# A change to a kernel

A Trainium2 kernel in raw Bass. Each change is traced through the code before it is run; then its result is given, and at the end why.

## The inputs

From the reference program:

~~~python
kernel_name = 'mk_seq_postln_d1_jaxref_r8_f053d9'
~~~

The reference program's inputs, by name, type and shape:

~~~text
L0_attn_q: float32 [4, 512, 128]
L0_attn_Wq: float32 [128, 128]
L0_attn_Wk: float32 [128, 128]
L0_attn_Wv: float32 [128, 128]
L0_attn_Wo: float32 [128, 128]
L0_attn_bo: float32 [128]
L0_ffn_Wqkv: float32 [6, 128, 3072]
L0_ffn_q_scale: float32 [6, 64]
L0_ffn_k_scale: float32 [6, 64]
L0_ffn_Wo: float32 [6, 1024, 128]
L0_ffn_ln_g: float32 [6, 128]
L0_ffn_ln_b: float32 [6, 128]
L0_ffn_W1: float32 [6, 128, 682]
L0_ffn_b1: float32 [6, 682]
L0_ffn_W2: float32 [6, 341, 128]
L0_ffn_b2: float32 [6, 128]
~~~

## The kernel

This version passes the check below. Parts that the changes do not touch are left out, as marked.

~~~python
from contextlib import ExitStack
import numpy as np
import concourse.bass as bass
from concourse import mybir
F32 = mybir.dt.float32
BF16 = mybir.dt.bfloat16
F16 = mybir.dt.float16
U16 = mybir.dt.uint16
ALU = mybir.AluOpType
ACT = mybir.ActivationFunctionType
AX = mybir.AxisListType
P = 128
B, L, C = 4, 512, 128
TPB = L // P
TPL = B * TPB
LN_EPS = 1e-5
XW = L + 8
# ... lines 18 to 23 left out
HEADS, DH = 16, 64
INNER = HEADS * DH
PAIRS = HEADS // 2
WIN = 32
WPT = P // WIN
FF = int(C * 4 * 2 / 3)
FCH = -(-FF // P)
BIAS = 2 * FF + FCH * P
FFN_COLS = BIAS + 2 * FCH + 3
STAGED = 3
GH = 4
# ... lines 35 to 42 stand in the diff
    with ExitStack() as ctx:
        def sb(name, shape, dt=F32):
            return ctx.enter_context(nc.sbuf_tensor(name, shape, dt))
        def sem(name):
            return ctx.enter_context(nc.semaphore(name))
        w_sb = sb("a_w", [P, 3 * C])
        wo_sb = sb("a_wo", [P, C])
        bo_sb = sb("a_bo", [P, C])
        relu_sb = sb("a_relu", [P, 2, P], F16)
        slope_sb = sb("a_slope", [P, AH, 2, P], F16)
        qT = sb("a_qT", [AROWS, AH, L], BF16)
# ... lines 54 to 66 left out
        prob = sb("a_prob", [P, 2, 4, L])
        oT = sb("a_oT", [P, L])
        rden = sb("a_rden", [P, TPB, 4])
# ... lines 70 to 72 left out
        stats = sb("a_stats", [P, TPB, 6])
        mv = sb("a_mv", [P, TPB, 2])
        rstd = sb("a_rstd", [P, TPB])
        x1 = sb("a_x1", [P, TPB, P])
# ... lines 77 to 80 left out
        loaded, boot, k_zero, step_ok = sem("a_loaded"), sem("a_boot"), sem("a_k_zero"), sem("a_step_ok")
        xT_mm, xT_ok, qkv_mm, qkv_ok, v_ok, split_ok, cut_ok, chain = map(
            sem, ["a_xT_mm", "a_xT_ok", "a_qkv_mm", "a_qkv_ok", "a_v_ok", "a_split_ok", "a_cut_ok", "a_chain"])
        turnq_mm, turnk_mm, qT_ok, kT_ok, p1_mm, max_ok, m_ok, m_mm, mT_ok, mrow_ok = map(
            sem, ["a_turnq_mm", "a_turnk_mm", "a_qT_ok", "a_kT_ok", "a_p1_mm", "a_max_ok", "a_m_ok", "a_m_mm",
                  "a_mT_ok", "a_mrow_ok"])
        sT_mm, exp_ok, o_mm, oT_ok, back_mm, rden_ok, o_ok, oc_mm, oc_ok, y_mm = map(
            sem, ["a_sT_mm", "a_exp_ok", "a_o_mm", "a_oT_ok", "a_back_mm", "a_rden_ok", "a_o_ok", "a_oc_mm", "a_oc_ok",
                  "a_y_mm"])
        sum_ok, res_ok, bn_ok, mv_ok, eps_ok, rstd_ok, x1_ok, x1T_mm, xw_ok = map(
            sem, ["a_sum_ok", "a_res_ok", "a_bn_ok", "a_mv_ok", "a_eps_ok", "a_rstd_ok", "a_x1_ok", "a_x1T_mm",
# ... lines 92 to 155 left out
            def scores(b, g, j, half):
                if j == 0 and half == 0:
                    pe.wait_ge(mrow_ok, (b * 4 + g + 1) * 48)
                u = 8 * g + 2 * j + half
                upto(pe, exp_ok, b, 32, u - 1)
                for n in range(2):
                    h = 4 * g + 2 * half + n
                    out = sT_bank[:, 2 * half + n, :]
                    pe.matmul(out, kT[:, h, j * P:(j + 1) * P], qT[:, h, :], start=True, stop=True)
                    for piece in range(SLOPE_PARTS[h]):
                        last = pe.matmul(out[:, j * P:(j + 1) * P], relu_sb[:, 1, :], slope_sb[:, h, piece, :],
                                         start=False, stop=True, skip_group_check=True)
                last.then_inc(sT_mm, 1)
# ... lines 169 to 186 left out
            def project(b):
                if b:
                    pe.wait_ge(xT_ok, b)
                for t in range(TPB):
                    last = pe.matmul(misc[:, t, :], x1_tok[:, b * TPB + t, :], ident[:], start=True, stop=True,
                                     is_transpose=True)
                last.then_inc(xT_mm, 1)
                pe.wait_ge(xT_ok, b + 1)
                if b:
                    pe.wait_ge(qkv_ok, 2 * b)
                for t in range(TPB):
                    last = pe.matmul(sT_bank[:, t, 0:3 * C], xT[:, b % 2, t, :], w_sb[:], start=True, stop=True)
                last.then_inc(qkv_mm, 1)
# ... lines 200 to 218 left out
            def project_out(b):
                upto(pe, oc_ok, b, 1, 1)
                for t in range(TPB):
                    last = pe.matmul(misc[:, t, :], ocT[:, t, :], wo_sb[:], start=True, stop=True)
                last.then_inc(y_mm, 1)
# ... lines 224 to 286 left out
            def copy(out, in_):
                return act.activation(out, in_, ACT.Copy)
# ... lines 289 to 495 left out
    to = wv_in[:, k].rearrange("p (q a d) -> p a q d", a=2, d=DH)[:, a]
    at = 2 * INNER + a * (INNER // 2)
    return to, wqkv[layer][:, at:at + INNER // 2].rearrange("p (q d) -> p q d", d=DH)
def fold_values(nc, wqkv, wo, wv_in, wo_in, loaded, wvo, ident):
    with ExitStack() as ctx:
# ... lines 501 to 503 left out
        turn_mm, wvT_ok, fold_mm, even_ok, odd_ok = (
            ctx.enter_context(nc.semaphore(n)) for n in ("v_turn_mm", "wvT_ok", "fold_mm", "wvo_even_ok", "wvo_odd_ok"))
# ... lines 506 to 516 left out
            def turn(l):
                pe.wait_ge(loaded[l % STAGED], 48 * (l // STAGED + 1))
                if l:
                    pe.wait_ge(wvT_ok, l)
                for p in range(PAIRS):
                    last = pe.matmul(turned[:, p, :], wv_in[:, l % STAGED, p * P:(p + 1) * P], ident[:], start=True, stop=True, is_transpose=True)
                last.then_inc(turn_mm, 1)
# ... lines 524 to 553 left out
def projection_block(wqk, wqkv, layer, part, half):
    to = wqk[:, layer % 2, part, half, :].rearrange("p (h d) -> p h d", d=DH // 2)
    columns = wqkv[layer][:, part * INNER:(part + 1) * INNER].rearrange("p (h g d) -> p g h d", g=2, d=DH // 2)
    return to, columns[:, half]
def local_layers(nc, args, state, held):
    (wqkv, ffn, qk_scales, rot_base, masks) = args
    x_shift, ident, halfneg, eps = state
    (wqk_sb, wvo, ffn_sb), (qk_loaded, ffn_loaded) = held
    with ExitStack() as ctx:
        def sb(name, shape, dt=F32):
            return ctx.enter_context(nc.sbuf_tensor(name, shape, dt))
        def ps(name, shape):
            return ctx.enter_context(nc.psum_tensor(name, shape, F32))
        def sem(name):
            return ctx.enter_context(nc.semaphore(name))
        w1_sb, w2_sb = ffn_sb[:, 0:2 * FF], ffn_sb[:, 2 * FF:2 * FF + FCH * P]
        b_lin, b_gate = (ffn_sb[:, BIAS + FCH * k:BIAS + FCH * (k + 1)] for k in range(2))
        b2_sb, ln_g, ln_b = (ffn_sb[:, BIAS + 2 * FCH + k:BIAS + 2 * FCH + k + 1] for k in range(3))
        scale_sb = sb("scale_sb", [P, 4, DEPTH])
        rot_sb = sb("rot_sb", [P, 4, L])
        mask_sb = sb("mask_sb", [P, 8, 2 * WIN])
        tiny = sb("tiny", [P, 1])
        same_head = sb("same_head", [P, P])
        pick_head = sb("pick_head", [P, GH])
        sq = sb("sq", [P, 2, L])
        sumk = sb("sumk", [P, L])
        sumq = sb("sumq", [P, L])
        rk = sb("rk", [P, L])
        rq = sb("rq", [P, 2, TPB * GH])
        rq8 = sb("rq8", [P, 2, TPB * GH])
        pk = sb("pk", [P, 4, L])
# ... lines 585 to 600 stand in the diff
        mv = sb("mv", [P, TPB, 2])
        rstd = sb("rstd", [P, TPB])
        xn = sb("xn", [P, TPB, P])
        xnT = sb("xnT", [P, L])
        hid = sb("hid", [P, FCH, L])
        bank_a = ps("bank_a", [P, 2, L])
        bank_z = ps("bank_z", [P, WPT, L])
        bank_y = ps("bank_y", [P, L])
        bank_f = ps("bank_f", [P, L])
# ... lines 610 to 623 stand in the diff
        kpad_in, qpair_in, prev_in = sem("kpad_in"), sem("qpair_in"), sem("prev_in")
        def after(eng, s, n, each=1):
            if n >= 0:
                eng.wait_ge(s, (n + 1) * each)
        def quarter(n):
            return 0 <= n < QUARTERS
        def unit_at(s, stage):
            u, left = divmod(s - LAG_FF - stage, GROUPS)
            return u if left == 0 and 0 <= u < UNITS else None
        def rows_at(s):
            u, left = divmod(s - 1, GROUPS)
            return u if left == 0 and 0 <= u < UNITS else None
        def layer_of(u):
            return u // B
        def cols(u, lo=0, hi=P, shift=0):
            at = (u % B) * XW + shift
            return x_shift[lo:hi, at:at + L]
        def tile_cols(u, t):
            at = (u % B) * XW + t * P
            return x_shift[:, at:at + P]
        block = ctx.enter_context(nc.Block())
        @block.sync
        def _(sp):
            for hh in range(GH):
                for part in range(2):
                    for half in range(2):
                        at = 2 * part * DH + half * (DH // 2)
                        sp.dma_start(scale_sb[32 * hh:32 * hh + 32, 2 * part + half, :],
                                     qk_scales.rearrange("a (l n) -> (a n) l", l=DEPTH)[at:at + DH // 2], allow_slow_non_contiguous=True
                                     ).then_inc(const_in, 16)
            sp.dma_start(rot_sb[:], rot_base).then_inc(const_in, 16)
            sp.dma_start(mask_sb[:], masks).then_inc(const_in, 16)
            def load_projection(layer):
                for part in range(2):
                    for half in range(2):
                        sp.dma_start(*projection_block(wqk_sb, wqkv, layer, part, half)).then_inc(qk_loaded, 16)
            def step(s):
# ... lines 661 to 679 stand in the diff
                    after(sp, xk_ok, u)
                    after(sp, z_mm, 4 * (u - 2) + 3)
                    sp.dma_start(xk_prev[WIN:P, u % 2], xk_own[0:P - WIN, u % 2]).then_inc(prev_in, 16)
                    sp.dma_start(xk_prev[0:WIN, u % 2, 1:TPB], xk_own[P - WIN:P, u % 2, 0:TPB - 1]).then_inc(prev_in, 16)
                layer, left = divmod(s, 16)
# ... lines 685 to 691 stand in the diff
            sp.wait_ge(prev_zero, 1)
            sp.wait_ge(kpad_zero, 1)
            for s in range(STEPS_ALL):
                step(s)
        @block.tensor
        def _(pe):
            def project(n, part, mm):
                u, g = divmod(n, GROUPS)
                for half in range(2):
                    last = pe.matmul(bank_a[:, half, :],
                                     wqk_sb[:, layer_of(u) % 2, part, half, g * P:(g + 1) * P], cols(u),
                                     start=True, stop=True)
                last.then_inc(mm, 1)
            def weigh_rows(n):
                u = n // GROUPS
                for t in range(TPB):
                    for c, rows in enumerate((xk_prev, xk_own)):
                        for w in range(WPT):
                            at = slice(WIN * w, WIN * w + WIN)
                            last = pe.matmul(bank_z[:, w, t * P:(t + 1) * P], rows[at, u % 2, t, :],
# ... lines 712 to 726 stand in the diff
                        for w in range(WPT):
# ... lines 728 to 735 stand in the diff
                n = min(P, FF - j * P)
                return pe.matmul(out[0:n, :], w1_sb[:, half * FF + j * P:half * FF + j * P + n], xnT[:],
                                 start=True, stop=True)
            def turn(out, tiles, mm):
                for t in range(TPB):
                    last = pe.matmul(out[:, t * P:(t + 1) * P], tiles(t), ident[:], start=True, stop=True,
# ... lines 742 to 749 stand in the diff
                    after(pe, sqq_ok, n - 1)
# ... lines 751 to 840 stand in the diff
        @block.scalar
# ... lines 842 to 909 stand in the diff
                step(s)
# ... lines 911 to 923 stand in the diff
                    after(pool, sumk_mm, n - 1)
                    pool.tensor_tensor(sumk[:], sq[:, 0, :], sq[:, 1, :], ALU.add).then_inc(sumk_ok, 1)
# ... lines 926 to 940 stand in the diff
                    pool.tensor_tensor(qfin[:, 1, :], pq[:, 2, :], pq[:, 3, :], ALU.add).then_inc(qfin_ok, 1)
            pool.memset(tiny[:], 1e-37)
            pool.memset(same_head[:], 0.0)
            pool.memset(pick_head[:], 0.0)
            pool.memset(xk_prev[:].rearrange("p a t c -> p (a t c)"), 0.0).then_inc(prev_zero, 1)
            pool.wait_ge(prev_zero, 1)
            for hh in range(GH):
                pool.memset(same_head[32 * hh:32 * hh + 32, 32 * hh:32 * hh + 32], 1.0)
                last = pool.memset(pick_head[32 * hh:32 * hh + 32, hh:hh + 1], 1.0)
            last.then_inc(const_ok, 1)
            for s in range(STEPS_ALL):
# ... lines 952 to 1043 stand in the diff
def last_norm(nc, out, x_shift, x1_tok, ident, halfneg, eps):
    out_v = out.rearrange("b (t p) c -> b p t c", p=P)
    with ExitStack() as ctx:
        def sb(name, shape, dt=F32):
            return ctx.enter_context(nc.sbuf_tensor(name, shape, dt))
        def sem(name):
            return ctx.enter_context(nc.semaphore(name))
        feat = sb("feat", [P, TPB, P])
        total = sb("total", [P, TPB, P])
        stats = sb("f_stats", [P, TPB, 6])
        mv = sb("f_mv", [P, TPB, 2])
        rstd = sb("f_rstd", [P, TPB])
        y = sb("f_y", [P, B, TPB, P])
        turned = ctx.enter_context(nc.psum_tensor("f_turned", [P, TPB, P], F32))
        feat_ok, turn_mm, sum_ok, bn_ok, mv_ok, eps_ok, rstd_ok, y_ok, stored = map(
            sem, ["feat_ok", "turn_mm", "sum_ok", "f_bn_ok", "f_mv_ok", "f_eps_ok", "f_rstd_ok", "f_y_ok", "stored"])
        block = ctx.enter_context(nc.Block())
        @block.scalar
        def _(act):
            for b in range(B):
# ... lines 1064 to 1069 left out
        def _(pe):
            for b in range(B):
# ... lines 1072 to 1079 left out
        def _(dve):
            for b in range(B):
# ... lines 1082 to 1084 left out
                dve.tensor_tensor(total[:], turned[:], x1_tok[:, b * TPB:(b + 1) * TPB, :], ALU.add).then_inc(sum_ok, 1)
# ... lines 1086 to 1092 left out
                last.then_inc(mv_ok, 1)
                dve.wait_ge(rstd_ok, b + 1)
# ... lines 1095 to 1099 left out
        def _(pool):
            for b in range(B):
                pool.wait_ge(mv_ok, b + 1)
                if b:
                    pool.wait_ge(y_ok, b)
                pool.tensor_tensor(rstd[:], mv[:, :, 1], eps[:], ALU.add).then_inc(eps_ok, 1)
                pool.wait_ge(eps_ok, b + 1)
# ... lines 1107 to 1116 left out
    half = np.arange(0, DH, 2, dtype=np.float32)
# ... lines 1118 to 1122 left out
    scale = np.power(base[None, :], power[:, None]).astype(np.float32)
    cos, sin = np.cos(freqs), np.sin(freqs)
# ... lines 1125 to 1130 left out
    ok = (j >= i) & (j <= i + WIN)
    first = ok & ~((np.arange(P)[:, None] < WIN) & (j < WIN))
# ... lines 1133 to 1137 left out
        part = (a.astype(np.float32).view(np.uint32) & np.uint32(0xFFFF0000)).view(np.float32)
# ... lines 1139 to 1152 left out
        back = np.where(tile > i, -1.0, 1.0)
        for part in three_parts(slope * inside):
# ... lines 1155 to 1158 left out
        for part in three_parts(np.broadcast_to(slope, (AH, L))):
# ... lines 1160 to 1172 left out
        def sb(name, shape, dt=F32):
            return ctx.enter_context(nc.sbuf_tensor(name, shape, dt))
# ... lines 1175 to 1183 left out
        qk_loaded, ffn_loaded = (ctx.enter_context(nc.semaphore(n)) for n in ("qk_loaded", "ffn_loaded"))
# ... lines 1185 to 1189 left out
        for part in range(2):
# ... lines 1191 to 1240 left out
~~~

## The check

Each version is built for the chip and then run in the instruction-level simulator with its race detector on. The run must end, and the outputs must be finite and agree with the reference within bounds. A version can fail by a data race, a semaphore race, a deadlock, NaN or inf, wrong values, a read of memory that it has not written, or a refusal by the build. The simulator fills memory that was never written with NaN and refuses most reads of bytes that still belong to an earlier tile. The race detector takes semaphore waits and drains, with what follows from them, as order. Queue order serves between TensorE's matmuls and transposes, except in the row-tile case below; on another engine it does not order a compute instruction's write after an earlier compute instruction's read, whatever the distance. It also counts as data races, when nothing orders them, two engines on one PSUM bank and 32-partition quadrant, reads included; two matmuls from different row tiles of one tiling mode into one bank and quadrant; and two Pool instructions in which different Q7 cores both read or both write the same 16 partitions, the cores being counted from each operand's start partition. A wait on an engine's compute instruction covers its earlier compute instructions. Most reads of SBUF or PSUM bytes last written under another tensor's name are refused, padding included.

## Change 1, to the kernel above

~~~diff
--- before.py
+++ after.py
@@ -35,8 +35,8 @@
 GROUPS = HEADS // GH
 UNITS = DEPTH * B
 QUARTERS = UNITS * GROUPS
-LAG_FF = 6
-STEPS_ALL = QUARTERS + 7
+LAG_FF = 7
+STEPS_ALL = QUARTERS + 9
 def alibi_attention(nc, args, state, first_weights):
     x, eye, wqkvT, woT, bo, q_const, k_const, relu_const, slope_const = args
     x_shift, x1_tok, ident, identb, halfneg, eps = state
@@ -585,16 +585,16 @@
         pq = sb("pq", [P, 4, L])
         kfin = sb("kfin", [P, 2, L])
         qfin = sb("qfin", [P, 2, L])
-        qpair = sb("qpair", [P, 2, 2, L])
-        kpad = sb("kpad", [P, 2, 2, 2, WIN + L])
-        s_in = sb("s_in", [P, TPB * GH, 2 * WIN])
+        qpair = sb("qpair", [P, 2, L])
+        kpad = sb("kpad", [P, 2, 2, WIN + L])
+        s_in = sb("s_in", [P, 2, TPB * GH, 2 * WIN])
         s_max = sb("s_max", [P, TPB * GH])
         lower = sb("lower", [P, 2, TPB * GH])
         prob = sb("prob", [P, 2, TPB * GH, 2 * WIN])
-        den = sb("den", [P, 2, TPB * GH])
+        den = sb("den", [P, TPB * GH])
         rden = sb("rden", [P, TPB * GH])
         pT = sb("pT", [P, 2, 2, TPB * GH, WIN])
-        zT = sb("zT", [P, WPT, TPB, GH, WIN])
+        zT = sb("zT", [P, 2, WPT, TPB, GH, WIN])
         xk_own = sb("xk_own", [P, 2, TPB, P])
         xk_prev = sb("xk_prev", [P, 2, TPB, P])
         stats = sb("stats", [P, TPB, 6])
@@ -610,14 +610,14 @@
         const_in, const_ok, prev_zero, kpad_zero = map(sem, ["const_in", "const_ok", "prev_zero", "kpad_zero"])
         k_mm, q_mm, sumk_mm, sumq_mm, s_mm, z_mm, y_mm = map(
             sem, ["k_mm", "q_mm", "sumk_mm", "sumq_mm", "s_mm", "z_mm", "y_mm"])
-        xk_mm, xt_mm, xnT_mm, gate1_mm, gate_mm, lin_mm, ff_mm = map(
-            sem, ["xk_mm", "xt_mm", "xnT_mm", "gate1_mm", "gate_mm", "lin_mm", "ff_mm"])
+        xk_mm, xt_mm, xnT_mm, gate_mm, lin_mm, ff_mm = map(
+            sem, ["xk_mm", "xt_mm", "xnT_mm", "gate_mm", "lin_mm", "ff_mm"])
         sqk_ok, sqq_ok, lnk_ok, rk_ok, lnq_ok, rq_ok, exp_ok, z01_ok, z23_ok, xk_ok, xnT_ok, gelu_ok = map(
             sem, ["sqk_ok", "sqq_ok", "lnk_ok", "rk_ok", "lnq_ok", "rq_ok", "exp_ok", "z01_ok", "z23_ok", "xk_ok",
                   "xnT_ok", "gelu_ok"])
         sqk0_ok, sqq0_ok, pk2_ok, pq2_ok = map(sem, ["sqk0_ok", "sqq0_ok", "pk2_ok", "pq2_ok"])
-        pk_ok, pq_ok, rden_ok, pT_ok, mask_ok, max_ok, rq8_ok, lower_ok = map(
-            sem, ["pk_ok", "pq_ok", "rden_ok", "pT_ok", "mask_ok", "max_ok", "rq8_ok", "lower_ok"])
+        pk_ok, pq_ok, floor_ok, den_ok, rden_ok, pT_ok, mask_ok, max_ok, rq8_ok, lower_ok = map(
+            sem, ["pk_ok", "pq_ok", "floor_ok", "den_ok", "rden_ok", "pT_ok", "mask_ok", "max_ok", "rq8_ok", "lower_ok"])
         xa_ok, xf_ok, bn_ok, mv_ok, xn_ok, hid_ok = map(sem, ["xa_ok", "xf_ok", "bn_ok", "mv_ok", "xn_ok", "hid_ok"])
         sumk_ok, sumq_ok, rotk_ok, kfin_ok, qfin_ok, pn_ok, eps_ok, rstd_ok = map(
             sem, ["sumk_ok", "sumq_ok", "rotk_ok", "kfin_ok", "qfin_ok", "pn_ok", "eps_ok", "rstd_ok"])
@@ -661,19 +661,19 @@
                 n = s
                 if quarter(n):
                     after(sp, kfin_ok, n)
-                    after(sp, s_mm, n - 2)
+                    after(sp, s_mm, n - 1)
                     for hh in range(GH):
                         p, e = hh // 2, hh % 2
                         for half in range(2):
                             to = 64 * e + 32 * half
-                            sp.dma_start(kpad[to:to + 32, n % 2, p, e, WIN:WIN + L],
+                            sp.dma_start(kpad[to:to + 32, p, e, WIN:WIN + L],
                                          kfin[32 * hh:32 * hh + 32, half, :]).then_inc(kpad_in, 16)
                     after(sp, qfin_ok, n)
                     for hh in range(GH):
                         p, e = hh // 2, hh % 2
                         for half in range(2):
                             to = 64 * e + 32 * half
-                            sp.dma_start(qpair[to:to + 32, n % 2, p, :],
+                            sp.dma_start(qpair[to:to + 32, p, :],
                                          qfin[32 * hh:32 * hh + 32, half, :]).then_inc(qpair_in, 16)
                 u = rows_at(s)
                 if u is not None:
@@ -685,7 +685,7 @@
                 if left == 2 and layer + 1 < DEPTH:
                     after(sp, q_mm, 16 * layer - 1)
                     load_projection(layer + 1)
-                layer, left = divmod(s - 22, 16)
+                layer, left = divmod(s - 4 * B - LAG_FF - 2, 16)
                 if left == 0 and 0 <= layer < DEPTH - 1:
                     after(sp, xf_ok, B * layer + B - 1)
                     sp.dma_start(ffn_sb[:], ffn[layer + 1]).then_inc(ffn_loaded, 16)
@@ -712,15 +712,15 @@
                                              pT[at, n % 2, c, t * GH:(t + 1) * GH, :].rearrange("p h q -> p (h q)"),
                                              start=(c == 0), stop=(c == 1), skip_group_check=True)
                 last.then_inc(z_mm, 1)
-            def project_out(n, heads):
+            def project_out(n):
                 u, g = divmod(n, GROUPS)
-                for hh in heads:
+                for hh in range(GH):
                     last = pe.matmul(bank_y[:].rearrange("p (t w q) -> p t w q", w=WPT, q=WIN),
                                      wvo[:, layer_of(u), GH * g + hh, :],
-                                     zT[:, :, :, hh, :].rearrange("p w t q -> p t w q"),
+                                     zT[:, n % 2, :, :, hh, :].rearrange("p w t q -> p t w q"),
                                      start=(g == 0 and hh == 0), stop=(g == GROUPS - 1 and hh == GH - 1),
                                      skip_group_check=True)
-                return last
+                last.then_inc(y_mm, 1)
             def scores(n):
                 for t in range(TPB):
                     for p in range(2):
@@ -728,8 +728,8 @@
                             at = t * P + w * WIN
                             c = (t % 2) * 2 * P + p * P
                             last = pe.matmul(bank_z[WIN * w:WIN * w + WIN, t // 2, c:c + P],
-                                             qpair[:, n % 2, p, at:at + WIN],
-                                             kpad[:, n % 2, p, :, at:at + 2 * WIN], start=True, stop=True,
+                                             qpair[:, p, at:at + WIN],
+                                             kpad[:, p, :, at:at + 2 * WIN], start=True, stop=True,
                                              skip_group_check=True)
                 last.then_inc(s_mm, 1)
             def first_half(out, u, half, j):
@@ -742,8 +742,8 @@
                                      is_transpose=True)
                 last.then_inc(mm, 1)
             def step(s):
-                n, c, e = s, s - 1, s - 3
-                u_sum, u_norm, u_gate, u_out = (unit_at(s, k) for k in range(4))
+                n, c, e, h = s, s - 1, s - 3, s - 4
+                u_sum, u_back, u_gate, u_lin, u_out = (unit_at(s, k) for k in (1, 2, 3, 4, 5))
                 u_rows = rows_at(s)
                 if quarter(n):
                     after(pe, qk_loaded, layer_of(n // GROUPS), 64)
@@ -751,90 +751,91 @@
                     after(pe, pq_ok, n - 1)
                     after(pe, xf_ok, n // GROUPS - B)
                     project(n, 1, k_mm)
+                if quarter(c):
+                    after(pe, sumq_ok, c)
+                    after(pe, floor_ok, c)
+                    v = unit_at(s - 1, 3)
+                    if v is not None:
+                        after(pe, gelu_ok, v)
+                    v = unit_at(s - 1, 4)
+                    if v is not None:
+                        after(pe, hid_ok, v)
+                    for t in range(TPB):
+                        last = pe.matmul(bank_f[:, t * GH:(t + 1) * GH], sumq[:, t * P:(t + 1) * P], pick_head[:],
+                                         start=True, stop=True, skip_group_check=True)
+                    last.then_inc(sumq_mm, 1)
+                    after(pe, kpad_in, c, 128)
+                    after(pe, qpair_in, c, 128)
+                    after(pe, z01_ok, c - 3)
+                    scores(c)
+                if quarter(n):
+                    after(pe, sqk_ok, n)
+                    after(pe, pk_ok, n)
+                    project(n, 0, q_mm)
+                    after(pe, sumk_ok, n)
+                    after(pe, lnq_ok, n - 1)
+                    pe.matmul(bank_f[:], same_head[:], sumk[:], start=True, stop=True).then_inc(sumk_mm, 1)
                 if quarter(e):
                     after(pe, pT_ok, e)
-                    after(pe, mask_ok, min(e + 1, QUARTERS - 1))
-                    u = e // GROUPS
-                    after(pe, xk_ok, u)
-                    after(pe, prev_in, u, 32)
-                    v = unit_at(s - 1, 1)
+                    after(pe, mask_ok, min(c, QUARTERS - 1))
+                    after(pe, xk_ok, e // GROUPS)
+                    after(pe, prev_in, e // GROUPS, 32)
+                    v = unit_at(s, 2)
+                    if v is not None:
+                        after(pe, xn_ok, v)
+                    v = unit_at(s - 1, 2)
                     if v is not None:
                         after(pe, xnT_ok, v)
-                    v = unit_at(s - 1, 2)
+                    v = unit_at(s - 1, 3)
+                    if v is not None:
+                        after(pe, gelu_ok, v)
+                    v = unit_at(s - 1, 4)
                     if v is not None:
                         after(pe, hid_ok, v)
-                    v = unit_at(s - 1, 3)
+                    v = unit_at(s - 1, 5)
                     if v is not None:
                         after(pe, xf_ok, v)
                     v = rows_at(s - 1)
                     if v is not None:
                         after(pe, xk_ok, v)
                     weigh_rows(e)
-                if quarter(n):
-                    after(pe, sqk_ok, n)
-                    after(pe, pk_ok, n)
-                    project(n, 0, q_mm)
+                if quarter(h):
+                    after(pe, z01_ok, h)
+                    after(pe, z23_ok, h)
+                    if h % GROUPS == 0:
+                        after(pe, xa_ok, h // GROUPS - 1)
+                    project_out(h)
                 if quarter(e):
-                    after(pe, z01_ok, e)
                     after(pe, z23_ok, e)
-                    if e % GROUPS == 0:
-                        after(pe, xa_ok, e // GROUPS - 1)
-                    project_out(e, (0, 1))
-                if quarter(n):
-                    after(pe, sumk_ok, n)
-                    after(pe, lnq_ok, n - 1)
-                    v = unit_at(s, 1)
-                    if v is not None:
-                        after(pe, xn_ok, v)
-                    v = unit_at(s - 1, 2)
-                    if v is not None:
-                        after(pe, hid_ok, v)
-                    pe.matmul(bank_f[:], same_head[:], sumk[:], start=True, stop=True).then_inc(sumk_mm, 1)
-                if quarter(e):
-                    project_out(e, (2, 3)).then_inc(y_mm, 1)
-                if u_norm is not None:
-                    after(pe, xn_ok, u_norm)
+                if u_sum is not None:
+                    after(pe, xa_ok, u_sum)
+                    turn(bank_z[:, 2, :], lambda t: tile_cols(u_sum, t), xt_mm)
+                if u_rows is not None:
+                    turn(bank_z[:, 2, :], lambda t: tile_cols(u_rows, t), xk_mm)
+                if u_back is not None:
+                    after(pe, xn_ok, u_back)
                     turn(bank_z[:, 3, :], lambda t: xn[:, t, :], xnT_mm)
-                if u_rows is not None:
-                    turn(bank_z[:, 3, :], lambda t: tile_cols(u_rows, t), xk_mm)
+                if u_gate is not None:
+                    after(pe, ffn_loaded, layer_of(u_gate), 16)
+                    after(pe, xnT_ok, u_gate)
+                    after(pe, floor_ok, min(n, QUARTERS - 1))
+                    for j in range(FCH):
+                        last = first_half((bank_z[:, 2, :], bank_z[:, 3, :], bank_f)[j], u_gate, 1, j)
+                    last.then_inc(gate_mm, 1)
+                if u_lin is not None:
+                    after(pe, gelu_ok, u_lin)
+                    after(pe, floor_ok, min(n, QUARTERS - 1))
+                    after(pe, lnq_ok, min(c, QUARTERS - 1))
+                    for j in range(FCH):
+                        last = first_half((bank_z[:, 2, :], bank_z[:, 3, :], bank_f)[j], u_lin, 0, j)
+                    last.then_inc(lin_mm, 1)
                 if u_out is not None:
                     after(pe, hid_ok, u_out)
                     for j in range(FCH):
                         m = min(P, FF - j * P)
-                        last = pe.matmul(bank_z[:, 2, :], w2_sb[0:m, j * P:(j + 1) * P], hid[0:m, j, :],
+                        last = pe.matmul(bank_z[:, 3, :], w2_sb[0:m, j * P:(j + 1) * P], hid[0:m, j, :],
                                          start=(j == 0), stop=(j == FCH - 1))
                     last.then_inc(ff_mm, 1)
-                if u_gate is not None:
-                    after(pe, ffn_loaded, layer_of(u_gate), 16)
-                    after(pe, xnT_ok, u_gate)
-                    first_half(bank_z[:, 2, :], u_gate, 1, 0)
-                    first_half(bank_z[:, 3, :], u_gate, 1, 1).then_inc(gate1_mm, 1)
-                    after(pe, lnk_ok, min(n, QUARTERS - 1))
-                    first_half(bank_f, u_gate, 1, 2).then_inc(gate_mm, 1)
-                if quarter(c):
-                    after(pe, kpad_in, c, 128)
-                    after(pe, qpair_in, c, 128)
-                    after(pe, z01_ok, c - 2)
-                    scores(c)
-                if quarter(n):
-                    after(pe, sumq_ok, n)
-                    after(pe, lnk_ok, n)
-                    if u_gate is not None:
-                        after(pe, gelu_ok, u_gate)
-                    for t in range(TPB):
-                        last = pe.matmul(bank_f[:, t * GH:(t + 1) * GH], sumq[:, t * P:(t + 1) * P], pick_head[:],
-                                         start=True, stop=True, skip_group_check=True)
-                    last.then_inc(sumq_mm, 1)
-                if u_sum is not None:
-                    after(pe, xa_ok, u_sum)
-                    after(pe, lnq_ok, min(n, QUARTERS - 1))
-                    turn(bank_f, lambda t: tile_cols(u_sum, t), xt_mm)
-                if u_gate is not None:
-                    after(pe, gelu_ok, u_gate)
-                    after(pe, lnq_ok, min(n, QUARTERS - 1))
-                    for j in range(FCH):
-                        last = first_half((bank_z[:, 2, :], bank_z[:, 3, :], bank_f)[j], u_gate, 0, j)
-                    last.then_inc(lin_mm, 1)
             pe.wait_ge(const_ok, 1)
             for s in range(STEPS_ALL):
                 step(s)
@@ -842,68 +843,69 @@
         def _(act):
             def copy(out, in_):
                 return act.activation(out, in_, ACT.Copy)
+            def exponentials(n, lo, hi):
+                for i in range(lo, hi):
+                    last = act.activation(prob[:, n % 2, i, :], s_in[:, n % 2, i, :], ACT.Exp,
+                                          bias=lower[:, n % 2, i:i + 1], scale=rq8[:, n % 2, i:i + 1])
+                return last
             def step(s):
-                n, c, e = s, s - 1, s - 3
-                u_norm, u_gate = unit_at(s, 1), unit_at(s, 2)
+                n, c, d, e = s, s - 1, s - 2, s - 3
+                u_back, u_gelu = unit_at(s, 2), unit_at(s, 4)
                 u_rows = rows_at(s)
+                if u_gelu is not None:
+                    act.preload_act_table(ACT.Gelu)
+                    after(act, gate_mm, u_gelu)
+                    after(act, ff_mm, u_gelu - 1)
+                    for j, bank in ((2, bank_f), (0, bank_z[:, 2, :]), (1, bank_z[:, 3, :])):
+                        m = min(P, FF - j * P)
+                        last = act.activation(hid[0:m, j, :], bank[0:m, :], ACT.Gelu, bias=b_gate[0:m, j:j + 1])
+                    last.then_inc(gelu_ok, 1)
+                    act.preload_act_table_set("natural_log_exp_and_others")
+                if quarter(d):
+                    after(act, lower_ok, d)
+                    after(act, pT_ok, d - 2)
+                    after(act, den_ok, d - 2)
+                    exponentials(d, 0, 5)
                 if quarter(n):
                     after(act, k_mm, n)
                     after(act, sumq_ok, n - 1)
                     act.activation(sq[:, 0, :], bank_a[:, 0, :], ACT.Square).then_inc(sqk0_ok, 1)
+                if quarter(c):
+                    after(act, sumq_mm, c)
+                    after(act, rq8_ok, c - 2)
+                    act.activation(rq[:, c % 2], bank_f[:, 0:TPB * GH], ACT.Ln, bias=tiny[:]).then_inc(lnq_ok, 1)
+                    after(act, lnq_ok, c)
+                    act.activation(rq[:, c % 2], rq[:, c % 2], ACT.Exp, scale=-0.5).then_inc(rq_ok, 1)
+                if quarter(n):
                     after(act, pk2_ok, n)
                     act.activation(sq[:, 1, :], bank_a[:, 1, :], ACT.Square).then_inc(sqk_ok, 1)
-                if quarter(e):
-                    after(act, z_mm, e)
-                    after(act, y_mm, e - 1)
-                    z = zT[:].rearrange("p w t h q -> p w (t h q)")
-                    copy(z[:, 0:2, :], bank_z[:, 0:2, :]).then_inc(z01_ok, 1)
-                    copy(z[:, 2:4, :], bank_z[:, 2:4, :]).then_inc(z23_ok, 1)
+                if quarter(d):
+                    exponentials(d, 5, TPB * GH).then_inc(exp_ok, 1)
                 if quarter(n):
                     after(act, q_mm, n)
                     after(act, sumk_ok, n)
                     act.activation(sq[:, 0, :], bank_a[:, 0, :], ACT.Square).then_inc(sqq0_ok, 1)
                     after(act, pq2_ok, n)
                     act.activation(sq[:, 1, :], bank_a[:, 1, :], ACT.Square).then_inc(sqq_ok, 1)
-                    after(act, sumk_mm, n)
-                    after(act, kfin_ok, n - 1)
-                    act.activation(rk[:], bank_f[:], ACT.Ln, bias=tiny[:]).then_inc(lnk_ok, 1)
+                    after(act, floor_ok, n)
+                    act.activation(rk[:], rk[:], ACT.Ln).then_inc(lnk_ok, 1)
                     after(act, lnk_ok, n)
                     act.activation(rk[:], rk[:], ACT.Exp, scale=-0.5).then_inc(rk_ok, 1)
-                if u_norm is not None:
-                    after(act, ffn_loaded, layer_of(u_norm), 16)
-                    after(act, xnT_mm, u_norm)
-                    after(act, lin_mm, u_norm - 1)
-                    act.activation(xnT[:], bank_z[:, 3, :], ACT.Identity, bias=ln_b, scale=ln_g).then_inc(xnT_ok, 1)
+                if quarter(e):
+                    after(act, z_mm, e)
+                    after(act, y_mm, e - 2)
+                    z = zT[:, e % 2].rearrange("p w t h q -> p w (t h q)")
+                    copy(z[:, 0:2, :], bank_z[:, 0:2, :]).then_inc(z01_ok, 1)
+                    copy(z[:, 2:4, :], bank_z[:, 2:4, :]).then_inc(z23_ok, 1)
                 if u_rows is not None:
                     after(act, xk_mm, u_rows)
                     after(act, z_mm, 4 * (u_rows - 2) + 3)
-                    copy(xk_own[:, u_rows % 2].rearrange("p t c -> p (t c)"), bank_z[:, 3, :]).then_inc(xk_ok, 1)
-                if u_gate is not None:
-                    act.preload_act_table(ACT.Gelu)
-                    after(act, gate1_mm, u_gate)
-                    after(act, ff_mm, u_gate - 1)
-                    for j, bank in enumerate((bank_z[:, 2, :], bank_z[:, 3, :], bank_f)):
-                        m = min(P, FF - j * P)
-                        if j == 2:
-                            after(act, gate_mm, u_gate)
-                        last = act.activation(hid[0:m, j, :], bank[0:m, :], ACT.Gelu, bias=b_gate[0:m, j:j + 1])
-                    last.then_inc(gelu_ok, 1)
-                    act.preload_act_table_set("natural_log_exp_and_others")
-                if quarter(n):
-                    after(act, sumq_mm, n)
-                    after(act, rq8_ok, n - 2)
-                    act.activation(rq[:, n % 2], bank_f[:, 0:TPB * GH], ACT.Ln, bias=tiny[:]).then_inc(lnq_ok, 1)
-                    after(act, lnq_ok, n)
-                    act.activation(rq[:, n % 2], rq[:, n % 2], ACT.Exp, scale=-0.5).then_inc(rq_ok, 1)
-                if quarter(c):
-                    after(act, lower_ok, c)
-                    after(act, pT_ok, c - 2)
-                    after(act, rden_ok, c - 2)
-                    for i in range(TPB * GH):
-                        last = act.activation(prob[:, c % 2, i, :], s_in[:, i, :], ACT.Exp,
-                                              bias=lower[:, c % 2, i:i + 1], scale=rq8[:, c % 2, i:i + 1],
-                                              accum_out=den[:, c % 2, i:i + 1])
-                    last.then_inc(exp_ok, 1)
+                    copy(xk_own[:, u_rows % 2].rearrange("p t c -> p (t c)"), bank_z[:, 2, :]).then_inc(xk_ok, 1)
+                if u_back is not None:
+                    after(act, ffn_loaded, layer_of(u_back), 16)
+                    after(act, xnT_mm, u_back)
+                    after(act, lin_mm, u_back - 1)
+                    act.activation(xnT[:], bank_z[:, 3, :], ACT.Identity, bias=ln_b, scale=ln_g).then_inc(xnT_ok, 1)
             act.preload_act_table_set("natural_log_exp_and_others")
             act.wait_ge(const_ok, 1)
             for s in range(STEPS_ALL):
@@ -911,13 +913,18 @@
         @block.gpsimd
         def _(pool):
             def step(s):
-                n, d = s, s - 2
-                u_norm = unit_at(s, 1)
-                if u_norm is not None:
-                    after(pool, mv_ok, u_norm)
-                    after(pool, xn_ok, u_norm - 1)
+                n, e = s, s - 3
+                u_back = unit_at(s, 2)
+                if quarter(e):
+                    after(pool, rden_ok, e)
+                    pool.tensor_tensor(prob[:, e % 2], prob[:, e % 2],
+                                       rden[:].unsqueeze(2).broadcast_to([P, TPB * GH, 2 * WIN]),
+                                       ALU.mult).then_inc(pn_ok, 1)
+                if u_back is not None:
+                    after(pool, mv_ok, u_back)
+                    after(pool, xn_ok, u_back - 1)
                     pool.tensor_tensor(rstd[:], mv[:, :, 1], eps[:, 0:TPB], ALU.add).then_inc(eps_ok, 1)
-                    after(pool, eps_ok, u_norm)
+                    after(pool, eps_ok, u_back)
                     pool.tensor_tensor(rstd[:], rstd[:], halfneg[:, 0:TPB], ALU.pow).then_inc(rstd_ok, 1)
                 if quarter(n):
                     after(pool, sqk_ok, n)
@@ -926,15 +933,14 @@
                     after(pool, pk_ok, n)
                     pool.tensor_tensor(pk[:, 0, :], pk[:, 0, :], pk[:, 1, :], ALU.subtract)
                     pool.tensor_tensor(pk[:, 2, :], pk[:, 2, :], pk[:, 3, :], ALU.add).then_inc(rotk_ok, 1)
-                if quarter(d):
-                    after(pool, rden_ok, d)
-                    pool.tensor_tensor(prob[:, d % 2], prob[:, d % 2],
-                                       rden[:].unsqueeze(2).broadcast_to([P, TPB * GH, 2 * WIN]),
-                                       ALU.mult).then_inc(pn_ok, 1)
-                if quarter(n):
                     after(pool, sqq_ok, n)
                     after(pool, sumq_mm, n - 1)
                     pool.tensor_tensor(sumq[:], sq[:, 0, :], sq[:, 1, :], ALU.add).then_inc(sumq_ok, 1)
+                    after(pool, rk_ok, n)
+                    after(pool, rotk_ok, n)
+                    after(pool, kpad_in, n - 1, 128)
+                    pool.tensor_tensor(kfin[:, 0, :], rk[:], pk[:, 0, :], ALU.mult)
+                    pool.tensor_tensor(kfin[:, 1, :], rk[:], pk[:, 2, :], ALU.mult).then_inc(kfin_ok, 1)
                     after(pool, pq_ok, n)
                     after(pool, qpair_in, n - 1, 128)
                     pool.tensor_tensor(qfin[:, 0, :], pq[:, 0, :], pq[:, 1, :], ALU.subtract)
@@ -952,92 +958,99 @@
                 step(s)
         @block.vector
         def _(dve):
-            def products(n, part, out, mm, first_square, second_ok, ok):
-                after(dve, mm, n)
+            def factors(n, part):
                 layer = layer_of(n // GROUPS)
                 first, second = (scale_sb[:, 2 * part + half, layer:layer + 1] for half in range(2))
-                cos, sin = rot_sb[:, 2 * part, :], rot_sb[:, 2 * part + 1, :]
-                x1, x2 = bank_a[:, 0, :], bank_a[:, 1, :]
-                dve.scalar_tensor_tensor(out[:, 1, :], x2, second, sin, ALU.mult, ALU.mult)
-                dve.scalar_tensor_tensor(out[:, 2, :], x2, second, cos, ALU.mult, ALU.mult).then_inc(second_ok, 1)
-                after(dve, first_square, n)
-                dve.scalar_tensor_tensor(out[:, 0, :], x1, first, cos, ALU.mult, ALU.mult)
-                dve.scalar_tensor_tensor(out[:, 3, :], x1, first, sin, ALU.mult, ALU.mult).then_inc(ok, 1)
+                return first, second, rot_sb[:, 2 * part, :], rot_sb[:, 2 * part + 1, :]
+            def second_products(n, part, out):
+                first, second, cos, sin = factors(n, part)
+                dve.scalar_tensor_tensor(out[:, 1, :], bank_a[:, 1, :], second, sin, ALU.mult, ALU.mult)
+                return dve.scalar_tensor_tensor(out[:, 2, :], bank_a[:, 1, :], second, cos, ALU.mult, ALU.mult)
+            def first_products(n, part, out):
+                first, second, cos, sin = factors(n, part)
+                dve.scalar_tensor_tensor(out[:, 0, :], bank_a[:, 0, :], first, cos, ALU.mult, ALU.mult)
+                return dve.scalar_tensor_tensor(out[:, 3, :], bank_a[:, 0, :], first, sin, ALU.mult, ALU.mult)
             def step(s):
-                n, c, d = s, s - 1, s - 2
-                u_sum, u_norm, u_gate, u_out = (unit_at(s, k) for k in range(4))
+                n, c, d, e = s, s - 1, s - 2, s - 3
+                u_add, u_sum, u_back, u_lin, u_out = (unit_at(s, k) for k in (0, 1, 2, 4, 5))
                 if quarter(n):
+                    after(dve, k_mm, n)
                     after(dve, kfin_ok, n - 1)
-                    products(n, 1, pk, k_mm, sqk0_ok, pk2_ok, pk_ok)
+                    second_products(n, 1, pk).then_inc(pk2_ok, 1)
+                    after(dve, sqk0_ok, n)
+                    first_products(n, 1, pk).then_inc(pk_ok, 1)
+                if quarter(e):
+                    after(dve, pn_ok, e)
+                    after(dve, z_mm, e - 2)
+                    dve.transpose(pT[:, e % 2].rearrange("p k h q -> p h k q"),
+                                  prob[:, e % 2].rearrange("p h (k n) -> p h k n", n=WIN)).then_inc(pT_ok, 1)
+                if u_back is not None:
+                    after(dve, rstd_ok, u_back)
+                    after(dve, xnT_mm, u_back - 1)
+                    for t in range(TPB):
+                        last = dve.tensor_scalar(xn[:, t, :], bank_z[:, 2, t * P:(t + 1) * P], mv[:, t, 0:1],
+                                                 rstd[:, t:t + 1], ALU.subtract, ALU.mult)
+                    last.then_inc(xn_ok, 1)
+                if quarter(c):
+                    after(dve, s_mm, c)
+                    after(dve, exp_ok, c - 2)
+                    dve.tensor_tensor(s_in[:, c % 2, 0:8, :], bank_z[:, 0, :].rearrange("p (h n) -> p h n", n=2 * WIN),
+                                      mask_sb[:], ALU.add)
+                    dve.tensor_tensor(s_in[:, c % 2, 8:16, :],
+                                      bank_z[:, 1, :].rearrange("p (h n) -> p h n", n=2 * WIN),
+                                      mask_sb[:, 4:5, :].broadcast_to([P, 8, 2 * WIN]), ALU.add).then_inc(mask_ok, 1)
+                if quarter(n):
+                    after(dve, q_mm, n)
+                    after(dve, qfin_ok, n - 1)
+                    second_products(n, 0, pq).then_inc(pq2_ok, 1)
+                    after(dve, sumk_mm, n)
+                    after(dve, kfin_ok, n - 1)
+                    dve.tensor_scalar(rk[:], bank_f[:], 1e-24, None, ALU.max).then_inc(floor_ok, 1)
+                    after(dve, sqq0_ok, n)
+                    first_products(n, 0, pq).then_inc(pq_ok, 1)
+                if quarter(c):
+                    after(dve, mask_ok, c)
+                    dve.tensor_reduce(s_max[:], s_in[:, c % 2], AX.X, ALU.max, negate=True).then_inc(max_ok, 1)
+                    after(dve, rq_ok, c)
+                    dve.tensor_scalar(rq8[:, c % 2], rq[:, c % 2], 1e12, 8.0, ALU.min, ALU.mult).then_inc(rq8_ok, 1)
+                    after(dve, max_ok, c)
+                    after(dve, rq8_ok, c)
+                    dve.tensor_tensor(lower[:, c % 2], s_max[:], rq8[:, c % 2], ALU.mult).then_inc(lower_ok, 1)
                 if quarter(d):
                     after(dve, exp_ok, d)
+                    dve.tensor_reduce(den[:], prob[:, d % 2], AX.X, ALU.add).then_inc(den_ok, 1)
+                    after(dve, den_ok, d)
                     after(dve, pn_ok, d - 1)
-                    dve.reciprocal(rden[:], den[:, d % 2]).then_inc(rden_ok, 1)
-                if u_norm is not None:
-                    after(dve, rstd_ok, u_norm)
-                    after(dve, xnT_mm, u_norm - 1)
-                    for t in range(TPB):
-                        last = dve.tensor_scalar(xn[:, t, :], bank_f[:, t * P:(t + 1) * P], mv[:, t, 0:1],
-                                                 rstd[:, t:t + 1], ALU.subtract, ALU.mult)
-                    last.then_inc(xn_ok, 1)
-                if quarter(n):
-                    after(dve, qfin_ok, n - 1)
-                    products(n, 0, pq, q_mm, sqq0_ok, pq2_ok, pq_ok)
-                    after(dve, rk_ok, n)
-                    after(dve, rotk_ok, n)
-                    after(dve, kpad_in, n - 1, 128)
-                    for half in range(2):
-                        last = dve.scalar_tensor_tensor(kfin[:, half, :], rk[:], 1e12, pk[:, 2 * half, :],
-                                                        ALU.min, ALU.mult)
-                    last.then_inc(kfin_ok, 1)
-                if u_sum is not None:
-                    after(dve, y_mm, 4 * u_sum + 3)
-                    lo, hi = cols(u_sum, 0, 64), cols(u_sum, 64, P, 1)
-                    dve.tensor_tensor(lo, bank_y[0:64, :], lo, ALU.add)
-                    dve.tensor_tensor(hi, bank_y[64:P, :], hi, ALU.add).then_inc(xa_ok, 1)
+                    dve.reciprocal(rden[:], den[:]).then_inc(rden_ok, 1)
                 if u_out is not None:
                     after(dve, ff_mm, u_out)
                     lo, hi = cols(u_out, 0, 64), cols(u_out, 64, P, 1)
-                    dve.scalar_tensor_tensor(lo, bank_z[0:64, 2, :], b2_sb[0:64], lo, ALU.add, ALU.add)
-                    dve.scalar_tensor_tensor(hi, bank_z[64:P, 2, :], b2_sb[64:P], hi, ALU.add,
+                    dve.scalar_tensor_tensor(lo, bank_z[0:64, 3, :], b2_sb[0:64], lo, ALU.add, ALU.add)
+                    dve.scalar_tensor_tensor(hi, bank_z[64:P, 3, :], b2_sb[64:P], hi, ALU.add,
                                              ALU.add).then_inc(xf_ok, 1)
-                if quarter(d):
-                    after(dve, pn_ok, d)
-                    after(dve, z_mm, d - 2)
-                    dve.transpose(pT[:, d % 2].rearrange("p k h q -> p h k q"),
-                                  prob[:, d % 2].rearrange("p h (k n) -> p h k n", n=WIN)).then_inc(pT_ok, 1)
-                if quarter(c):
-                    after(dve, s_mm, c)
-                    after(dve, exp_ok, c - 1)
-                    dve.tensor_tensor(s_in[:, 0:8, :], bank_z[:, 0, :].rearrange("p (h n) -> p h n", n=2 * WIN),
-                                      mask_sb[:], ALU.add)
-                    dve.tensor_tensor(s_in[:, 8:16, :], bank_z[:, 1, :].rearrange("p (h n) -> p h n", n=2 * WIN),
-                                      mask_sb[:, 4:5, :].broadcast_to([P, 8, 2 * WIN]), ALU.add).then_inc(mask_ok, 1)
-                    after(dve, rq_ok, c)
-                    dve.tensor_scalar(rq8[:, c % 2], rq[:, c % 2], 1e12, 8.0, ALU.min, ALU.mult).then_inc(rq8_ok, 1)
-                    after(dve, mask_ok, c)
-                    dve.tensor_reduce(s_max[:], s_in[:], AX.X, ALU.max, negate=True).then_inc(max_ok, 1)
-                    after(dve, max_ok, c)
-                    after(dve, rq8_ok, c)
-                    dve.tensor_tensor(lower[:, c % 2], s_max[:], rq8[:, c % 2], ALU.mult).then_inc(lower_ok, 1)
+                if u_add is not None:
+                    after(dve, y_mm, 4 * u_add + 3)
+                    lo, hi = cols(u_add, 0, 64), cols(u_add, 64, P, 1)
+                    dve.tensor_tensor(lo, bank_y[0:64, :], lo, ALU.add)
+                    dve.tensor_tensor(hi, bank_y[64:P, :], hi, ALU.add).then_inc(xa_ok, 1)
                 if u_sum is not None:
                     after(dve, xt_mm, u_sum)
                     after(dve, xn_ok, u_sum - 1)
                     for t in range(TPB):
-                        last = dve.bn_stats(stats[:, t, :], bank_f[:, t * P:(t + 1) * P])
+                        last = dve.bn_stats(stats[:, t, :], bank_z[:, 2, t * P:(t + 1) * P])
                     last.then_inc(bn_ok, 1)
                     after(dve, bn_ok, u_sum)
                     for t in range(TPB):
                         last = dve.bn_aggr(mv[:, t, :], stats[:, t, :])
                     last.then_inc(mv_ok, 1)
-                if u_gate is not None:
-                    after(dve, lin_mm, u_gate)
+                if u_lin is not None:
+                    after(dve, lin_mm, u_lin)
                     for j, bank in enumerate((bank_z[:, 2, :], bank_z[:, 3, :], bank_f)):
                         m = min(P, FF - j * P)
                         last = dve.scalar_tensor_tensor(hid[0:m, j, :], bank[0:m, :], b_lin[0:m, j:j + 1],
                                                         hid[0:m, j, :], ALU.add, ALU.mult)
                     last.then_inc(hid_ok, 1)
-            dve.memset(kpad[:].rearrange("p a b c n -> p (a b c n)"), 0.0).then_inc(kpad_zero, 1)
+            dve.memset(kpad[:].rearrange("p a b n -> p (a b n)"), 0.0).then_inc(kpad_zero, 1)
             dve.wait_ge(const_in, 16 * 18)
             for s in range(STEPS_ALL):
                 step(s)
~~~

### Trace

1. Hunks in the diff's order.
- Constants: `LAG_FF` 6→7, `STEPS_ALL` QUARTERS+7→+9.
- Buffers: `qpair`, `kpad` and `den` lose a slot; `s_in` and `zT` gain one.
- Semaphores: `gate1_mm` goes; `floor_ok` and `den_ok` arrive.
- sync: the `kpad` DMA waits for `s_mm` n-1; the ffn load moves to s-25 for B=4.
- PE helpers: `project_out(n)` covers four heads and reads `zT[:, n % 2]`; `scores` uses single slots.
- PE step: sumq and scores run for c=s-1, weigh for e=s-3, out projection for h=s-4. Transposes, gate, lin and out go to `bank_z` 2/3 and `bank_f`, in stages 1 to 5.
- ACT: exponentials run for d=s-2 in two parts, without `accum_out`; Gelu moves to stage 4 at the head of the step.
- Pool: normalise for e, kfin taken over, rstd at stage 2.
- DVE: products split, floor into `rk`, den by reduce, new order `u_out`, `u_add`, `u_sum`, `u_lin`.

2. Step counts. Stage k of unit u is at s=4u+7+k. The last unit, u=UNITS-1, has add at QUARTERS+3, sum at +4, back at +5, gate at +6, lin at +7 and out at +8. `range(QUARTERS + 9)` ends at QUARTERS+8, so every stage runs. For add, `y_mm` 4u+3 comes from h=4u+3 at s=4u+7, earlier in the PE queue order of the same step than any stage work.

3. Single `kpad`/`qpair`. Can DMA n overwrite data while scores(n-1) read it? SP waits `after(sp, s_mm, n - 1)`, and PE issues scores(n-1) at step n. Scores wait for `kpad_in` and `qpair_in` at (c+1)*128, and the next DMAs are issued only after that `s_mm`, so no later increment can fill the count. Pool overwrites kfin only after `kpad_in` n-1. This holds.

4. The `s_in`, `prob` and `den` chain. DVE writes `s_in[c%2]` after `exp_ok` c-2. ACT writes `prob[d%2]` after `pT_ok` d-2 and `den_ok` d-2. `den` is reduced, `den_ok` waited, then the reciprocal follows `pn_ok` d-1. The new reduction reads what `exp_ok` covers. Nothing is unwritten here.

5. Is there a cycle within a step, say s=9? PE: project k(9), sumq(8), scores(8), q(9), sumk(9), weigh(6), out projection(5). ACT: Exp(7) first part, square k, Ln for 8, second square, rest of Exp(7), q squares, rk after `floor_ok` 9, copies of z(6), xk, xnT. DVE: k products, transpose(6), xn(0), mask(8), q products with the floor, reductions. Pool: normalise(6), rstd(0), sumk, sumq, kfin after `rk_ok`. Each wait points to a place whose own predecessors are already passed: weigh(6) needs xn(0), whose `rstd_ok` needs stage 1 of step 8. `floor_ok` needs sumk, which needs `lnq_ok` 8, before the later ACT work. No cycle appears. At s=25 ACT's xnT for unit 4 waits for the ffn load; SP first waits for `xk_ok` 6, and ACT issues that copy before xnT. It closes too.

6. `bank_f`. sumq(c) waits `floor_ok` c, and gelu/hid of the previous step; sumk(n) waits `lnq_ok` n-1; gate and lin wait `floor_ok`. In the tail gate at QUARTERS+2, the last Ln read is covered by `pT_ok` QUARTERS-1, reached through rq8, lower, exp, den and pn.

7. `bank_z` 2/3 in a middle trip. lin is at s=4u+11; DVE reads banks 2, 3 and f up to `hid_ok`. At the next step, 4u+12, bank 2 is reused by `turn(bank_z[:, 2, :], ... xt_mm)` of unit u+1. What orders it after the hid read? Inside `if quarter(c)` and `if quarter(e)` there is `v = unit_at(s - 1, 4)` with `after(pe, hid_ok, v)`. With u=0, s=12, c=11, e=9: both blocks run and wait for `hid_ok` 0. The middle trip is ordered.

8. The same pair in the tail: u=UNITS-2, lin at s=QUARTERS+3, next step s=QUARTERS+4. There n=QUARTERS+4, c=QUARTERS+3, e=QUARTERS+1 and h=QUARTERS, none of them a quarter. All four guarded kinds of block are skipped, and both `hid_ok` waits with them. PE's first action is:
 `after(pe, xa_ok, u_sum)` with u_sum=UNITS-1, then the transposes into `bank_z[:, 2, :]`.
The `hid_ok` wait for u_out=UNITS-2 stands only later, in the `u_out` block.

9. Could `xa_ok` UNITS-1 cover the hid read? It is incremented by DVE in step QUARTERS+3, u_add=UNITS-1. In DVE's step `if u_add is not None:` stands before `if u_lin is not None:`. A wait on xa covers instructions before it, whereas the reads of `bank_z[:, 2, :]` by `scalar_tensor_tensor(hid...)` come after. DVE reaches those only after `lin_mm` UNITS-2.

10. Could another chain help? Before lin at QUARTERS+3, PE waited for `gelu_ok`, `floor_ok`, `lnq_ok` and, for h=QUARTERS-1, z copies; none depends on this hid. After lin, PE waits only for the xa count. xa itself depends on `y_mm` 4(UNITS-1)+3, issued before lin. Thus PE's transposes write bank 2, all four quadrants, while DVE's read of lin piece 0 is unordered. The Trainium skill's PSUM page says a TensorE write and a VectorE read in one bank and quadrant at once is an error; semaphores must guard it by bank. Here the very bytes are also overwritten.

11. Remaining tail places. At QUARTERS+5, xnT writes bank 3 after `xn_ok`, which covers DVE's earlier `xf_ok` read of UNITS-2. At QUARTERS+6 gate waits `xnT_ok`, with `xn_ok` already taken. At QUARTERS+7 lin waits `gelu_ok`. At QUARTERS+8 out waits `hid_ok`. These are ordered.

12. Operands: the Pool multiplications for kfin are SBUF only; DVE's floor has one PSUM input; xn, bn_stats and ff have one each. `zT` grows by 8 KiB per partition and `s_in` by 4 KiB, while `kpad` and `qpair` shrink by 8.25 KiB and 4 KiB, so space stays about level.

13. Weighing: the steady state is closed throughout. The single fault is at step QUARTERS+4, where the guards on `quarter(c)` and `quarter(e)` drop the `hid_ok` wait and `xa_ok` precedes the hid reads on DVE. The missing order exists on every schedule, and no deadlock precedes it. The forecast is a data race on `bank_z` bank 2 between PE's transposes for unit UNITS-1 and DVE's hid read for unit UNITS-2.

Verdict before the run: it fails with a data race (chance of passing: 5 in 100).

### Result

The version failed with a data race.

~~~text
PsumBankConflict: PSUM bank conflict (core 0): DVE READ(bank_z) and the earlier PE WRITE(bank_z) both use PSUM bank 4, partitions 0-31, and nothing orders them: the earlier instruction is PE instruction #10024 and engine DVE is only synchronized with PE instructions through #10020.
Prior Instruction I-16379 :  PE Matmult out=[dt.float32@bank_z_set+1408:[[2048, 128], [1, 128]]] in=[dt.float32@ident_set:[[128, 128], [1, 128]], dt.float32@x_shift_set+1944:[[2080, 128], [1, 128]]] start_tensor_calc=True stop_tensor_calc=True is_transpose=True tile_size=(128, 128) tile_position=(0, 0)  update:S[xt_mm]++1
Current Instruction I-26882 : DVE TensorScalarPtr wait:S[lin_mm]>=23 out=[dt.float32@hid_set:[[1536, 128], [1, 512]]] in=[dt.float32@bank_z_set+1024:[[2048, 128], [1, 512]], dt.float32@ffn_sb_set+1066:[[1075, 128], [1, 1]], dt.float32@hid_set:[[1536, 128], [1, 512]]] op0=AluOpType.add reverse0=False op1=AluOpType.mult reverse1=False apply_transpose=False is_tensor_scalar_addr=False is_scalar_tensor_tensor=True is_tensor_tensor_scan=False negate_second_output=False 
~~~

## Trying a fix

Steps 8 to 10 found this. `lin_mm`>=23 is DVE's wait for unit 22; its read at offset 1024 is `bank_z[:, 2, :]`. Offset 1408 is the last transpose of unit 23, PE #10024, beyond #10020. PE needs `hid_ok` of unit u_sum-1 before those transposes, with no quarter guard around it.

~~~diff
--- before.py
+++ after.py
@@ -810,4 +810,5 @@
                 if u_sum is not None:
                     after(pe, xa_ok, u_sum)
+                    after(pe, hid_ok, u_sum - 1)
                     turn(bank_z[:, 2, :], lambda t: tile_cols(u_sum, t), xt_mm)
                 if u_rows is not None:
~~~

`hid_ok` rises after the last DVE read of lin's banks, so the transposes of `u_sum` follow it. For unit 0 `after` skips the negative count. Elsewhere the guarded blocks already took the same count, so no deadlock should come: DVE needs only `lin_mm` of the preceding step for it. Buffers are unchanged. The remaining tail uses of banks 2, 3 and `bank_f` trace as ordered; a fault hidden in the last five steps is the main risk, and looks small. Chance of passing: 92 in 100.

The patched version passed the check.

The run confirms the forecast and shows no second fault; the patched version was not run on a chip. The patch cures the fault and gives up no overlap that the ordered steps had. "DVE needs only `lin_mm` of the preceding step for it" is false: the hid block stands last in DVE's step, behind waits such as `y_mm` of the `u_add` block. PE issues that `y_mm` by the preceding step, so no cycle follows.

## Why change 1 failed

A wait protects a bank only if it runs before the next write there, in the same step or an earlier one, the drain steps included. Before the change the sum transposes went to `bank_f`, one step after the `u_out` block, whose `hid_ok` wait has no quarter guard. The change puts them in that block's own step, ahead of it.

A chip could meet the fault too: the Trainium skill's PSUM page says that a TensorE write and a VectorE read in one bank and quadrant at the same time raise an error, and that the colliding read mostly gets wrong data.

The trace in hindsight. The forecast was right, and steps 8 to 10 decided it.

Step 12 is false in "`kpad` and `qpair` shrink by 8.25 KiB and 4 KiB". `kpad` goes from 8·544·4 = 17408 bytes to 8704, so it shrinks by 8.5 KiB. The conclusion that space stays about level stands.

The patched version keeps the buffers, the stage order and the change's other blocks, and its pass settles the doubts about deadlock, space and single slots in the simulator.

To carry over. When a pipeline gains stages that run past the last quarter, check each PSUM reuse in the drain steps for waits that sit inside a guard which is false there. Check also whether the remaining wait's increment comes after the read it should cover.
